# A change to a kernel

A Trainium2 kernel in raw Bass. Each change is traced through the code before it is run; then its result is given, and at the end why.

## The inputs

The reference program's inputs, by name, type and shape:

~~~text
x: float32 [8, 56, 128]
ctx_1024: float32 [8, 1500, 128]
L0_xattn_sa_ln_g: float32 [128]
L0_xattn_sa_ln_b: float32 [128]
L0_xattn_sa_in_w: float32 [384, 128]
L0_xattn_sa_in_b: float32 [384]
L0_xattn_sa_out_w: float32 [128, 128]
L0_xattn_sa_out_b: float32 [128]
L0_xattn_ca_q_ln_g: float32 [128]
L0_xattn_ca_q_ln_b: float32 [128]
L0_xattn_ca_kv_ln_g: float32 [128]
L0_xattn_ca_kv_ln_b: float32 [128]
L0_xattn_ca_in_w: float32 [384, 128]
L0_xattn_ca_in_b: float32 [384]
L0_xattn_ca_out_w: float32 [128, 128]
L0_xattn_ca_out_b: float32 [128]
L0_xattn_moe_ln_g: float32 [128]
L0_xattn_moe_ln_b: float32 [128]
L0_xattn_router_w: float32 [8, 128]
L0_xattn_router_b: float32 [8]
L0_xattn_e_fc1_w: float32 [8, 512, 128]
L0_xattn_e_fc1_b: float32 [8, 512]
L0_xattn_e_fc2_w: float32 [8, 128, 512]
L0_xattn_e_fc2_b: float32 [8, 128]
L1_xattn_Wq: float32 [128, 128]
L1_xattn_bq: float32 [128]
L1_xattn_Wk: float32 [128, 128]
L1_xattn_bk: float32 [128]
L1_xattn_Wv: float32 [128, 128]
L1_xattn_bv: float32 [128]
L1_xattn_Wo: float32 [128, 128]
L1_xattn_bo: float32 [128]
L1_xattn_ln_gamma: float32 [128]
L1_xattn_ln_beta: float32 [128]
~~~

## The kernel

This version passes the check below. Parts that the changes do not touch are left out, as marked.

~~~python
from contextlib import ExitStack
import numpy as np
import concourse.bass as bass
from concourse import mybir
ALU = mybir.AluOpType
ACT = mybir.ActivationFunctionType
AX = mybir.AxisListType
F32 = mybir.dt.float32
BF16 = mybir.dt.bfloat16
B, L, D, T = 8, 56, 128, 1500
H, DH = 16, 8
E, DFF = 8, 512
EPS = 1e-5
N = B * L
TT, TP = 4, 112
PAIRS = H // 2
PR = 2 * DH
K_PART = (0, 0, 0, 1, 1, 2)
Q_PART = (0, 1, 2, 0, 1, 0)
TERMS = len(K_PART)
SROWS = TERMS * PR
MROWS = 2
KROWS = SROWS + MROWS
PC = 2 * L
KC = 125
NCH = T // KC
STEPS = NCH
HSTEP = STEPS // 2
TPAD = KC * (NCH - 1) + 128
THIRD = T // 3
CPT = NCH // 3
VW = 9
VCOLS = 160
SCALE = float(DH) ** -0.5
TILES = PAIRS * 3
CPE = DFF // D
WB = 3
N_LN = 5
RB0, TRI0 = 3 * D, 3 * D + E
K_STEP, V_STEP, BACK_STEP, MX_STEP, FORTH_STEP, CTX_STEP = 1, 4, 5, 7, 8, STEPS - 3
def tiles_of_step():
    per = (2, 3, 3, 2, 2, 2, 2, 2, 2, 1, 1, 2)
    at = [sum(per[:k]) for k in range(STEPS + 1)]
    assert at[-1] == TILES and at[MX_STEP] >= TILES // 2
    return [range(at[k], at[k + 1]) for k in range(STEPS)]
STEP_TILES = tiles_of_step()
class Unit:
    def __init__(self, s, it, c):
        self.s, self.it, self.c = s, it, c
        self.par = c % 2
        self.u = c if it is None else it * 2 + c
    def __add__(self, d):
        return Unit(self.s, self.it, self.c + d)
    def exists(self):
        return self.it is not None or 0 <= self.c < B
    def count(self, per, off):
        base = (B * self.s + self.c) * per + off
        return base if self.it is None else self.it * (2 * per) + base
    def pass_par_count(self, per, off):
        base = self.c // 2 * per + off
        return base if self.it is None else self.it * per + base
    def par_count(self, per, off):
        base = (B // 2 * self.s + self.c // 2) * per + off
        return base if self.it is None else self.it * per + base
def wait(eng, sem, value):
    if not isinstance(value, int) or value > 0:
        eng.wait_ge(sem, value)
def run_windows(eng, s, window):
    window(Unit(s, None, 0))
    with eng.Fori(0, 2) as it:
        window(Unit(s, it, 1))
        window(Unit(s, it, 2))
    for u in range(5, B):
        window(Unit(s, None, u))
def build_kernel(nc, x_in, ctx_in, ctxT_in, watt_in, vec_in, rows_in, rwT_in, w1T_in, w2T_in, b2_in,
                 ident_in, out):
    with ExitStack() as ctx:
        def sb(name, shape, dt=F32):
            return ctx.enter_context(nc.sbuf_tensor(name, shape, dt))
        def sem(name):
            return ctx.enter_context(nc.semaphore(name))
        ST = ctx.enter_context(nc.psum_tensor("ST", [128, 2, 2, 512], F32))
        SM = ctx.enter_context(nc.psum_tensor("SM", [128, 2, 512], F32))
        PO = ctx.enter_context(nc.psum_tensor("PO", [128, 512], F32))
        MI = ctx.enter_context(nc.psum_tensor("MI", [128, 512], F32))
        ident = sb("ident", [128, 128])
        identb = sb("identb", [128, 128], BF16)
        vec = sb("vec", [128, 3 * WB + 2 * N_LN + E * CPE])
        rows = sb("rows", [TP, 3 * D + E + E * E])
        watt = sb("watt", [128, 3, 4, 128])
        rwT = sb("rwT", [128, E])
        b2 = sb("b2", [E, 128])
# ... lines 93 to 117 left out
        PT = sb("PT", [128, 2, 2, 4 * PC])
        po = sb("po", [128, 2 * PC])
        on = sb("on", [L, 2, H, DH])
        rden = sb("rden", [L, H])
        attnT = sb("attnT", [128, N])
        mxp = sb("mxp", [PC, PAIRS, 3])
        nmx = sb("nmx", [PC, 4])
        mparts = sb("mparts", [PC, MROWS, 4], BF16)
        mrow = sb("mrow", [MROWS * 4, 2, PC], BF16)
# ... lines 127 to 149 left out
        def bias_q(layer):
            return vec[:, WB * layer:WB * layer + 1]
        def bias_k(layer):
            return vec[:, WB * layer + 1:WB * layer + 2]
        def bias_v(layer):
            return vec[:, WB * layer + 2:WB * layer + 3]
        def ln_vec(n, which):
            at = 3 * WB + 2 * n + which
            return vec[:, at:at + 1]
        LN_SA, LN_CAQ, LN_CAKV, LN_MOE, LN_L1 = range(N_LN)
        X_LN = (LN_SA, LN_CAQ, LN_MOE, LN_L1)
# ... lines 161 to 169 left out
        lnt_full, hT_ready, qp_full, qf_ready, qp_read, qr_ready, q2_ready, qsplit_ready = (
            sem("lnt_full"), sem("hT_ready"), sem("qp_full"), sem("qf_ready"), sem("qp_read"),
            sem("qr_ready"), sem("q2_ready"), sem("qsplit_ready"))
# ... lines 173 to 188 left out
        xt_full, xt_evac, kp_full, k_evac, kr_done, k2_done, k3_done, vp_full, v_evac = (
            sem("xt_full"), sem("xt_evac"), sem("kp_full"), sem("k_evac"), sem("kr_done"), sem("k2_done"),
            sem("k3_done"), sem("vp_full"), sem("v_evac"))
        kst_loaded = [[sem(f"kst_loaded{h}{p}") for p in range(2)] for h in range(2)]
        qst_ready, sm_full, sm_red, nmx_ready, m1_ready, mparts_ready, mx_full, mx_evac = (
            sem("qst_ready"), sem("sm_full"), sem("sm_red"), sem("nmx_ready"), sem("m1_ready"),
            sem("mparts_ready"), sem("mx_full"), sem("mx_evac"))
        shift_loaded = [[sem(f"shift_loaded{h}{p}") for p in range(2)] for h in range(2)]
        st_full, exp_done, pv_done, po_evac, pot_full, rden_ready, norm_done, ont_full, ont_evac = (
            sem("st_full"), sem("exp_done"), sem("pv_done"), sem("po_evac"), sem("pot_full"),
            sem("rden_ready"), sem("norm_done"), sem("ont_full"), sem("ont_evac"))
# ... lines 200 to 208 left out
        def _(sp):
            sp.dma_start(xt[:], x_in.rearrange("(t p) d -> p t d", p=TP)).then_inc(ld_x, 16)
            sp.dma_start(ident[:], ident_in).then_inc(ld_x, 16)
            sp.dma_start(vec[:], vec_in).then_inc(ld_vec, 16)
            sp.dma_start(watt[:], watt_in.rearrange("l w i o -> i l w o")).then_inc(ld_w, 16)
            def load_ctx(n):
                if n.it is not None or n.c >= 2:
                    sp.wait_ge(xt_full, (n + -2).count(3, 3))
                src = ctx_in[bass.ds(n.u, 1)].rearrange("a (p c) d -> (a p) c d", c=NCH)
                sp.dma_start(cx[n.par][:], src).then_inc(ld_ctx[n.par], 16)
            def load_xT(n):
                sp.wait_ge(vp_full, (n + -2).count(3, 3))
                src = ctxT_in[bass.ds(n.u, 1)].rearrange("a d t -> (a d) t")
                sp.dma_start(xT[n.par][:], src).then_inc(ld_xT[n.par], 16)
# ... lines 223 to 227 left out
            def load_expert(e, j):
                sp.dma_start(w1s[j], w1T_in[bass.ds(e, 1)].rearrange("a i f -> (a i) f")).then_inc(ld_exp[j], 16)
                sp.dma_start(w2s[j], w2T_in[bass.ds(e, 1)].rearrange("a f c d -> (a f) c d")).then_inc(ld_exp[j], 16)
            def load_qall(n):
                sp.wait_ge(qsplit_ready, n + 1)
                for t in range(TERMS):
                    for hh in range(2):
                        dst = qall[t * PR + hh * DH:t * PR + (hh + 1) * DH, :, hh, :]
                        src = qsplit[hh * 64:(hh + 1) * 64, Q_PART[t], :]
                        sp.dma_start(dst, src).then_inc(qall_loaded, 16)
            sp.wait_ge(consts_ready, 1)
            for stack in kst:
                width = stack.shape[2]
                sp.dma_start(stack[SROWS:KROWS], ones_rows[:, 0:width].unsqueeze(1).broadcast_to(
                    [MROWS, PAIRS, width])).then_inc(ld_ones, 16)
            load_qall(0)
            sp.wait_ge(sa_ksplit, 1)
# ... lines 245 to 251 left out
            def restack(n, half):
                split = n.count(3, 3) if n.it is None else sp.to_reg(n.count(3, 3))
                if n.s or n.it is not None or n.c >= 2:
                    sp.wait_ge(st_full, (n + -2).count(STEPS, HSTEP * (half + 1)))
                sp.wait_ge(k3_done, split)
                for t in range(TERMS):
                    sp.dma_start(kst[n.par][t * PR:(t + 1) * PR, 4 * half:4 * half + 4, 0:T],
                                 ksplit[n.par][64 * half:64 * half + 64, K_PART[t], :]
                                 ).then_inc(kst_loaded[half][n.par], 16)
            def shift(n, half):
                sp.wait_ge(mx_evac, n.count(2, half + 1))
                sp.dma_start(qst[n.par][SROWS:KROWS, 4 * half:4 * half + 4, :], mrow[:, half, :]
                             ).then_inc(shift_loaded[half][n.par], 16)
            def window(n):
                if n.s == 0 and (n + 3).exists():
                    load_ctx(n + 3)
                if (n + 1).exists():
                    restack(n + 1, 1)
                shift(n, 1)
                if n.s == 1 and (n + 3).exists():
                    load_xT(n + 3)
                if (n + 1).exists():
                    shift(n + 1, 0)
                if (n + 2).exists():
                    restack(n + 2, 0)
# ... lines 277 to 317 left out
            def token_rstd(n):
                pool.wait_ge(xvar_ready, n + 1)
                nc.gpsimd.tensor_tensor(xrstd[:], xvar[:], half_neg[0:TP, 0:TT], ALU.pow).then_inc(xrstd_ready, 1)
            def ctx_rstd(n):
                pool.wait_ge(cvar_ready, n.count(1, 1))
                nc.gpsimd.tensor_tensor(crstd[:], cvar[:], half_neg[0:KC, 0:NCH], ALU.pow).then_inc(crstd_ready, 1)
            def k_rest(n, i):
                wait(pool, k3_done, n.count(3, i - 2))
                pool.wait_ge(k_evac, n.count(6, 2 * i + 2))
                c = slice(THIRD * i, THIRD * (i + 1))
                nc.gpsimd.tensor_tensor(kr[:, c], kf[:, c], ksplit[n.par][:, 0, c], ALU.subtract).then_inc(kr_done, 1)
            def k_third_part(n, i):
                pool.wait_ge(k2_done, n.count(3, i + 1))
                c = slice(THIRD * i, THIRD * (i + 1))
                nc.gpsimd.tensor_tensor(ksplit[n.par][:, 2, c], kr[:, c], ksplit[n.par][:, 1, c],
                                        ALU.subtract).then_inc(k3_done, 1)
            def k_parts(n, ln_unit):
                k_rest(n, 0)
                k_rest(n, 1)
                k_third_part(n, 0)
                k_rest(n, 2)
                k_third_part(n, 1)
                k_third_part(n, 2)
                if ln_unit is not None:
                    ctx_rstd(ln_unit)
            def window(n):
                ln_unit = n + 3 if n.s == 0 and (n + 3).exists() else None
                if (n + 2).exists():
                    k_parts(n + 2, ln_unit)
# ... lines 347 to 371 left out
        def _(act):
            def evac_sa_v():
                for i in range(2):
                    act.wait_ge(sa_vp_full, i + 1)
                    if i == 0:
                        act.wait_ge(consts_ready, 2)
                    dst = vaug_sa[:, 4 * i:4 * i + 4, 0:H * VW].rearrange("k b (h c) -> k b h c", c=VW)[:, :, :, 0:DH]
                    nc.scalar.activation(dst, MI[0:L, :].rearrange("k (b h c) -> k b h c", b=4, c=DH),
                                         ACT.Copy).then_inc(sa_v_evac, 1)
            def evac_xT(n, thirds=range(3)):
                for i in thirds:
                    act.wait_ge(xt_full, n.count(3, i + 1))
                    if i == 0 and (n.it is not None or n.c >= 2):
                        act.wait_ge(vp_full, (n + -2).count(3, 3))
                    nc.scalar.activation(xT[n.par][:, THIRD * i:THIRD * (i + 1)], MI[:, 0:THIRD], ACT.Identity,
                                         bias=ln_vec(LN_CAKV, 1), scale=ln_vec(LN_CAKV, 0)).then_inc(xt_evac, 1)
            def evac_k(n, i):
                act.wait_ge(kp_full, n.count(3, i + 1))
                if i == 0:
                    for half in range(2):
                        wait(act, kst_loaded[half][n.par], n.par_count(16 * TERMS, 0))
                wait(act, kr_done, n.count(3, i - 2))
                c = slice(THIRD * i, THIRD * (i + 1))
                nc.scalar.activation(kf[:, c], MI[:, 0:THIRD], ACT.Identity, bias=bias_k(n.s + 1)).then_inc(k_evac, 1)
                nc.scalar.activation(ksplit[n.par][:, 0, c], MI[:, 0:THIRD], ACT.Identity,
                                     bias=bias_k(n.s + 1)).then_inc(k_evac, 1)
            def evac_v(n, i):
                act.wait_ge(vp_full, n.count(3, i + 1))
                if i == 0:
                    if n.s == 0 and n.it is None and n.c < 2:
                        act.wait_ge(consts_ready, 3)
                    else:
                        act.wait_ge(pv_done, (n + -2).count(STEPS, STEPS))
                dst = vaug[n.par][:, CPT * i:CPT * (i + 1), 0:H * VW].rearrange(
                    "k b (h c) -> k b h c", c=VW)[:, :, :, 0:DH]
                nc.scalar.activation(dst, MI[0:KC, :].rearrange("k (b h c) -> k b h c", b=CPT, c=DH),
                                     ACT.Copy).then_inc(v_evac, 1)
            def evac_mx(n, half):
                act.wait_ge(mx_full, n.count(2, half + 1))
                prev = n + -1
                if n.s or n.it is not None or n.c >= 1:
                    act.wait_ge(shift_loaded[half][prev.par], prev.par_count(16, 16))
                nc.scalar.activation(mrow[:, half, :], MI[:].bitcast(BF16)[0:MROWS * 4, 0:PC], ACT.Copy
                                     ).then_inc(mx_evac, 1)
            def exp_step(n, k):
                act.wait_ge(st_full, n.count(STEPS, k + 1))
                wait(act, pv_done, n.count(STEPS, k - 1))
                nc.scalar.activation(PT[:, k % 2], ST[:, k % 2, :, 0:4 * PC], ACT.Exp, scale=SCALE
                                     ).then_inc(exp_done, 1)
            def evac_po(n):
                act.wait_ge(pv_done, n.count(STEPS, STEPS))
                nc.scalar.activation(po[:], PO[:, 0:2 * PC], ACT.Copy).then_inc(po_evac, 1)
            def evac_on(n):
                act.wait_ge(ld_vec, 64)
                act.wait_ge(ont_full, n.count(1, 1))
                nc.scalar.activation(attnT[:, bass.ds(n.u * L, L)], MI[:, 0:L], ACT.Identity,
                                     bias=bias_v(n.s + 1)).then_inc(ont_evac, 1)
            def window(n):
                for k in range(STEPS):
                    exp_step(n, k)
                    if k == 0 and (n + -1).exists():
                        evac_po(n + -1)
                    if k == 0:
                        evac_mx(n, 1)
                    if k == MX_STEP and (n + 1).exists():
                        evac_mx(n + 1, 0)
                    if 0 <= k - K_STEP < 3 and (n + 2).exists():
                        evac_k(n + 2, k - K_STEP)
                    if 0 <= k - V_STEP < 3 and (n + 1).exists():
                        evac_v(n + 1, k - V_STEP)
                    if k == FORTH_STEP and (n + -1).exists():
                        evac_on(n + -1)
                    if 0 <= k - CTX_STEP < 3 and n.s == 0 and (n + 3).exists():
                        evac_xT(n + 3, (k - CTX_STEP,))
            def finish_pass(s):
                last = Unit(s, None, B - 1)
                evac_po(last)
                evac_on(last)
            act.wait_ge(ld_vec, 64)
            evac_sa_v()
# ... lines 452 to 455 left out
            act.wait_ge(sa_mx_full, 1)
            nc.scalar.activation(mrow_sa[:], MI[:].bitcast(BF16)[:, 0:PC], ACT.Copy).then_inc(sa_mx_evac, 1)
            for i in range(3):
                evac_v(u0, i)
            evac_xT(u1)
            for b in range(B + 3):
# ... lines 462 to 466 left out
                if 0 <= b - 1 < B:
                    act.wait_ge(sa_pv, b)
                    wait(act, sa_pot, b - 1)
                    nc.scalar.activation(po[:], PO[:, 0:2 * PC], ACT.Copy).then_inc(sa_po, 1)
                if 0 <= b - 3 < B:
                    act.wait_ge(sa_ont, b - 2)
# ... lines 473 to 489 left out
            def gelus(it):
                for i in range(2 * CPE):
                    act.wait_ge(ld_vec, 64)
                    act.wait_ge(fc1_full, it * (2 * CPE) + (i + 1))
                    if not isinstance(it, int) or i >= CPE:
                        act.wait_ge(fc2_step, it * (2 * CPE) + (i + 1 - CPE))
                    c = i % CPE
                    nc.scalar.activation(h1[:, c], ST[:, c // 2, c % 2, 0:N], ACT.Gelu,
                                         bias=vec[:, bass.ds(it * (2 * CPE) + (B1_AT + i), 1)]).then_inc(gelu_done, 1)
            gelus(0)
            with act.Fori(1, E // 2) as it:
# ... lines 501 to 505 left out
        def _(dve):
# ... lines 507 to 532 left out
            def split_q(n):
# ... lines 534 to 536 left out
                nc.vector.tensor_scalar(qf[:], MI[:, 0:N], bias_q(n), None, ALU.add).then_inc(qf_ready, 1)
                nc.vector.tensor_scalar(qsplit[:, 0], MI[:, 0:N], bias_q(n), None, ALU.add).then_inc(qp_read, 1)
                dve.wait_ge(qf_ready, n + 1)
                dve.wait_ge(qp_read, n + 1)
                nc.vector.tensor_tensor(qr[:], qf[:], qsplit[:, 0], ALU.subtract).then_inc(qr_ready, 1)
                dve.wait_ge(qr_ready, n + 1)
# ... lines 543 to 545 left out
            def split_k_sa():
                dve.wait_ge(sa_kp_full, 1)
                dve.wait_ge(qsplit_ready, 1)
                nc.vector.tensor_scalar(qf[:], MI[:, 0:N], bias_k(0), None, ALU.add).then_inc(sa_kf, 1)
                nc.vector.tensor_scalar(ks_sa[:, 0], MI[:, 0:N], bias_k(0), None, ALU.add).then_inc(sa_kp_read, 1)
                dve.wait_ge(sa_kf, 1)
                dve.wait_ge(sa_kp_read, 1)
                nc.vector.tensor_tensor(qr[:], qf[:], ks_sa[:, 0], ALU.subtract).then_inc(sa_kr, 1)
                dve.wait_ge(sa_kr, 1)
                nc.vector.tensor_copy(ks_sa[:, 1], qr[:]).then_inc(sa_k2, 1)
                dve.wait_ge(sa_k2, 1)
                nc.vector.tensor_tensor(ks_sa[:, 2], qr[:], ks_sa[:, 1], ALU.subtract).then_inc(sa_ksplit, 1)
            def ctx_stats(n, chunks):
                if chunks[0] == 0:
                    dve.wait_ge(ld_ctx[n.par], n.par_count(16, 16))
                for c in chunks:
                    last = nc.vector.bn_stats(cstat[:, c], cx[n.par][:, c])
                if chunks[-1] == NCH - 1:
                    last.then_inc(cstat_ready, 1)
            def ctx_aggregate(n):
                for c in range(NCH):
                    last = nc.vector.bn_aggr(cmv[:, c], cstat[:, c])
                last.then_inc(cmv_ready, 1)
                dve.wait_ge(cmv_ready, n.count(1, 1))
                nc.vector.tensor_scalar(cvar[:], cmv[:, :, 1], EPS, None, ALU.add).then_inc(cvar_ready, 1)
            def ctx_normalise(n, thirds=range(3)):
                dve.wait_ge(crstd_ready, n.count(1, 1))
                for i in thirds:
                    for c in range(CPT * i, CPT * (i + 1)):
                        last = nc.vector.tensor_scalar(cx[n.par][:, c], cx[n.par][:, c], cmv[:, c, 0:1],
                                                       crstd[:, c:c + 1], ALU.subtract, ALU.mult)
                    last.then_inc(cn_ready, 1)
            def k_second_part(n, i):
                dve.wait_ge(kr_done, n.count(3, i + 1))
                c = slice(THIRD * i, THIRD * (i + 1))
                nc.vector.tensor_copy(ksplit[n.par][:, 1, c], kr[:, c]).then_inc(k2_done, 1)
            def reduce_tile(n, j):
                dve.wait_ge(sm_full, n.count(TILES, j + 1))
                nc.vector.tensor_reduce(mxp[:, j // 3, j % 3:j % 3 + 1], SM[0:PC, j % 2, 0:THIRD], AX.X,
                                        ALU.max).then_inc(sm_red, 1)
            def max_parts(n, half):
                dve.wait_ge(sm_red, n.count(TILES, TILES // 2 * (half + 1)))
                nc.vector.tensor_reduce(nmx[:], mxp[:, 4 * half:4 * half + 4], AX.X, ALU.max, negate=True
                                        ).then_inc(nmx_ready, 1)
                wait(dve, mx_full, n.count(2, half))
                dve.wait_ge(nmx_ready, n.count(2, half + 1))
                nc.vector.tensor_copy(mparts[:, 0], nmx[:]).then_inc(m1_ready, 1)
                dve.wait_ge(m1_ready, n.count(2, half + 1))
                nc.vector.tensor_tensor(mparts[:, 1], nmx[:], mparts[:, 0], ALU.subtract).then_inc(mparts_ready, 1)
            def copy_q(par, u):
                src = qall[0:SROWS, :, :, bass.ds(u * L, L)].rearrange("r p h q -> r (p h) q")
                return nc.vector.tensor_copy(qst[par][0:SROWS].rearrange("r p (h q) -> r (p h) q", h=2), src)
            def place_q(n):
                if n.s == 0 and n.it is None and n.c == 0:
                    dve.wait_ge(qall_loaded, 16 * 2 * TERMS * 2)
                if n.s == 1 and n.it is None and n.c == 0:
                    dve.wait_ge(qall_loaded, 16 * 2 * TERMS * 3)
                if n.s or n.it is not None or n.c >= 2:
                    dve.wait_ge(st_full, (n + -2).count(STEPS, STEPS))
                copy_q(n.par, n.u).then_inc(qst_ready, 1)
            def normalise(full, rden_sem, done, full_at, rden_at, par):
                dve.wait_ge(full, full_at)
                heads = MI[0:L, :].rearrange("q (h x) -> q h x", x=32)
                nc.vector.reciprocal(rden[:], heads[:, :, DH]).then_inc(rden_sem, 1)
                dve.wait_ge(rden_sem, rden_at)
                nc.vector.tensor_tensor(on[:, par], heads[:, :, 0:DH],
                                        rden[:].unsqueeze(2).broadcast_to([L, H, DH]), ALU.mult).then_inc(done, 1)
            def normalise_unit(n):
                normalise(pot_full, rden_ready, norm_done, n.count(1, 1), n.count(1, 1), n.par)
            def add_projection(n):
                dve.wait_ge(op_full, n + 1)
                nc.vector.tensor_tensor(xt[:], xt[:], MI[0:TP, :].rearrange("p (t d) -> p t d", t=TT), ALU.add
                                        ).then_inc(x_proj, 1)
                dve.wait_ge(x_proj, n + 1)
                bo = rows[:, D * n:D * (n + 1)].unsqueeze(1).broadcast_to([TP, TT, D])
                nc.vector.tensor_tensor(xt[:], xt[:], bo, ALU.add).then_inc(x_added, 1)
            def window(n):
                nxt, k_unit = n + 1, n + 2
                ln_unit = n + 3 if n.s == 0 and (n + 3).exists() else None
                if nxt.exists():
                    place_q(nxt)
                else:
                    max_parts(n, 1)
                for k in range(STEPS):
                    if nxt.exists():
                        first, rest = STEP_TILES[k][0], STEP_TILES[k][1:]
                        if k == 6 and ln_unit is not None:
                            dve.wait_ge(cstat_ready, ln_unit.count(1, 1))
                        reduce_tile(nxt, first)
                        if k == 0:
                            max_parts(n, 1)
                    if k == BACK_STEP and (n + -1).exists():
                        normalise_unit(n + -1)
                    if nxt.exists():
                        for j in rest:
                            reduce_tile(nxt, j)
                        if TILES // 2 - 1 in STEP_TILES[k]:
                            max_parts(nxt, 0)
                    if 0 <= k - K_STEP - 1 < 3 and k_unit.exists():
                        k_second_part(k_unit, k - K_STEP - 1)
                    if ln_unit is not None:
                        if k in (3, 4, 5):
                            ctx_stats(ln_unit, range(4 * (k - 3), 4 * (k - 2)))
                        if k == 6:
                            ctx_aggregate(ln_unit)
                        if k in (8, 9, 10):
                            ctx_normalise(ln_unit, (k - 8,))
            every = range(NCH)
            u0, u1 = Unit(0, None, 0), Unit(0, None, 1)
            token_ln(0)
            nc.vector.tensor_copy(identb[:], ident[:]).then_inc(identb_ready, 1)
            split_q(0)
            split_k_sa()
# ... lines 659 to 669 left out
            for b in range(B):
                dve.wait_ge(sa_sm_full, b + 1)
                nc.vector.tensor_reduce(nmx_sa[:, :, b], SM[0:PC, b % 2, 0:N].rearrange("q (p k) -> q p k", p=PAIRS),
                                        AX.X, ALU.max, negate=True).then_inc(sa_red, 1)
                if b + 2 < B:
                    copy_q(b % 2, b + 2).then_inc(sa_qst, 1)
# ... lines 676 to 711 left out
            add_projection(0)
            token_ln(1)
            split_q(1)
            def start_pass(s):
                first = Unit(s, None, 0)
                place_q(first)
                for j in range(TILES):
                    reduce_tile(first, j)
                    if j == TILES // 2 + 1:
                        max_parts(first, 0)
            def finish_pass(s):
                normalise_unit(Unit(s, None, B - 1))
                add_projection(s + 1)
# ... lines 725 to 772 left out
            def add_experts(it):
                for j in range(2):
                    dve.wait_ge(fc2_step, it * (2 * CPE) + (j + 1) * CPE)
                    wait(dve, expert_added, it * 2 + j)
                    for t in range(TT):
                        last = nc.vector.scalar_tensor_tensor(
                            out=xt[:, t], in0=SM[0:TP, j, D * t:D * (t + 1)], scalar=gates[:, t, bass.ds(it * 2 + j, 1)],
                            in1=xt[:, t], op0=ALU.mult, op1=ALU.add)
                    last.then_inc(expert_added, 1)
# ... lines 782 to 790 left out
        def _(pe):
            mm = nc.tensor.matmul
            def misc_free(prev):
                if prev is not None:
                    pe.wait_ge(*prev)
            def transpose_tokens(n, prev):
                misc_free(prev)
                pe.wait_ge(xn_ready, n + 1)
                for t in range(TT):
                    last = nc.tensor.transpose(MI[:, TP * t:TP * (t + 1)], xn[:, t], ident[0:TP, 0:TP])
                last.then_inc(lnt_full, 1)
                return hT_ready, n + 1
            def project_q(n, ln):
                pe.wait_ge(hT_ready, ln + 1)
                mm(MI[:, 0:N], watt[:, n, 0], hT[:], start=True, stop=True).then_inc(qp_full, 1)
                return qp_read, n + 1
            def project_out(n, prev, done):
                misc_free(prev)
                pe.wait_ge(*done)
                for t in range(TT):
                    last = mm(MI[0:TP, D * t:D * (t + 1)], attnT[:, TP * t:TP * (t + 1)], watt[:, n, 3],
                              start=True, stop=True)
                last.then_inc(op_full, 1)
                return x_added, n + 1
            def transpose_ctx(n, i, prev):
                misc_free(prev)
                pe.wait_ge(cn_ready, n.count(3, i + 1))
                for c in range(CPT):
                    last = nc.tensor.transpose(MI[:, KC * c:KC * (c + 1)], cx[n.par][:, CPT * i + c],
                                               ident[0:KC, 0:KC])
                last.then_inc(xt_full, 1)
                return xt_evac, n.count(3, i + 1)
            def project_k(n, i, prev):
                misc_free(prev)
                if n.s == 0:
                    pe.wait_ge(xt_evac, n.count(3, i + 1))
                else:
                    pe.wait_ge(ld_xT[n.par], n.pass_par_count(16, 16))
                mm(MI[:, 0:THIRD], watt[:, n.s + 1, 1], xT[n.par][:, THIRD * i:THIRD * (i + 1)],
                   start=True, stop=True).then_inc(kp_full, 1)
                return k_evac, n.count(6, 2 * i + 2)
            def project_v(n, i, prev):
                misc_free(prev)
                if i == 0 and n.s == 0:
                    pe.wait_ge(xt_evac, n.count(3, 3))
                for c in range(CPT):
                    at = KC * (CPT * i + c)
                    last = mm(MI[0:KC, D * c:D * (c + 1)], xT[n.par][:, at:at + KC], watt[:, n.s + 1, 2],
                              start=True, stop=True)
                last.then_inc(vp_full, 1)
                return v_evac, n.count(3, i + 1)
            def transpose_max(n, half, prev):
                misc_free(prev)
                pe.wait_ge(mparts_ready, n.count(2, half + 1))
                nc.tensor.transpose(MI[:].bitcast(BF16)[0:MROWS * 4, 0:PC], mparts[:].rearrange("q m p -> q (m p)"),
                                    identb[0:PC, 0:PC]).then_inc(mx_full, 1)
                return mx_evac, n.count(2, half + 1)
            def transpose_po():
                for half in range(2):
                    for hh in range(2):
                        at = 256 * half + (128 - VW) * hh
                        last = mm(MI[0:L, at:at + 128], po[:, PC * half + L * hh:PC * half + L * (hh + 1)],
                                  ident[:], start=True, stop=True, skip_group_check=True)
                return last
            def output_back(n, prev):
                misc_free(prev)
                pe.wait_ge(po_evac, n.count(1, 1))
                transpose_po().then_inc(pot_full, 1)
                return norm_done, n.count(1, 1)
            def output_forth(n, prev):
                misc_free(prev)
                pe.wait_ge(norm_done, n.count(1, 1))
                mm(MI[:, 0:L], on[:, n.par].rearrange("q h d -> q (h d)"), ident[0:L, 0:L], start=True, stop=True
                   ).then_inc(ont_full, 1)
                return ont_evac, n.count(1, 1)
            def scores(n, k):
                half = k // HSTEP
                if k % HSTEP == 0:
                    pe.wait_ge(shift_loaded[half][n.par], n.par_count(16, 16))
                wait(pe, exp_done, n.count(STEPS, k - 1))
                for cc in range(2):
                    at = KC * (2 * (k % HSTEP) + cc)
                    for p in range(4):
                        last = mm(ST[:, k % 2, cc, PC * p:PC * (p + 1)], kst[n.par][:, 4 * half + p, at:at + 128],
                                  qst[n.par][:, 4 * half + p], start=True, stop=True)
                last.then_inc(st_full, 1)
            def max_tile(n, j):
                if j == 0:
                    pe.wait_ge(qst_ready, n.count(1, 1))
                    pe.wait_ge(kst_loaded[0][n.par], n.par_count(16 * TERMS, 16 * TERMS))
                if j == TILES // 2:
                    pe.wait_ge(kst_loaded[1][n.par], n.par_count(16 * TERMS, 16 * TERMS))
                wait(pe, sm_red, n.count(TILES, j - 1))
                at = THIRD * (j % 3)
                mm(SM[0:PC, j % 2, 0:THIRD], qst[n.par][0:SROWS, j // 3], kst[n.par][0:SROWS, j // 3, at:at + THIRD],
                   start=True, stop=True).then_inc(sm_full, 1)
            def values(n, k):
                half = k // HSTEP
                pe.wait_ge(exp_done, n.count(STEPS, k + 1))
                if k == 0:
                    wait(pe, po_evac, n.count(1, 0))
                if k < HSTEP:
                    pe.wait_ge(v_evac, n.count(3, (2 * k + 1) // CPT + 1))
                for cc in range(2):
                    c = 2 * (k % HSTEP) + cc
                    for p in range(4):
                        at = 2 * VW * (4 * half + p)
                        last = mm(PO[32 * p:32 * p + 32, PC * half:PC * (half + 1)], vaug[n.par][:, c, at:at + 32],
                                  PT[0:KC, k % 2, cc, PC * p:PC * (p + 1)], start=(k == 0 and cc == 0),
                                  stop=(k % HSTEP == HSTEP - 1 and cc == 1), skip_group_check=True)
                last.then_inc(pv_done, 1)
            def window(n):
                nxt, k_unit, prv = n + 1, n + 2, n + -1
                ln_unit = n + 3 if n.s == 0 and (n + 3).exists() else None
                if not prv.exists():
                    prev = (mx_evac, n.count(2, 1))
                elif n.s == 0 and k_unit.exists():
                    prev = (xt_evac, k_unit.count(3, 3))
                else:
                    pe.wait_ge(v_evac, n.count(3, 3))
                    prev = (ont_evac, n.count(1, -1))
                for k in range(STEPS):
                    scores(n, k)
                    tiles = list(STEP_TILES[k]) if nxt.exists() else []
                    if tiles:
                        max_tile(nxt, tiles[0])
                    if k == MX_STEP and nxt.exists():
                        prev = transpose_max(nxt, 0, prev)
                    if k == BACK_STEP and prv.exists():
                        prev = output_back(prv, prev)
                    if k:
                        values(n, k - 1)
                    elif prv.exists():
                        values(prv, STEPS - 1)
                    for j in tiles[1:-1]:
                        max_tile(nxt, j)
                    if 0 <= k - K_STEP < 3 and k_unit.exists():
                        prev = project_k(k_unit, k - K_STEP, prev)
                    if 0 <= k - V_STEP < 3 and nxt.exists():
                        prev = project_v(nxt, k - V_STEP, prev)
                    if k == FORTH_STEP and prv.exists():
                        prev = output_forth(prv, prev)
                    if 0 <= k - CTX_STEP < 3 and ln_unit is not None:
                        prev = transpose_ctx(ln_unit, k - CTX_STEP, prev)
                    if len(tiles) > 1:
                        max_tile(nxt, tiles[-1])
                    if k == 0:
                        prev = transpose_max(n, 1, prev)
                return prev
            u0, u1 = Unit(0, None, 0), Unit(0, None, 1)
            pe.wait_ge(ld_x, 32)
            prev = transpose_tokens(0, None)
            pe.wait_ge(ld_w, 16)
            prev = project_q(0, 0)
            misc_free(prev)
            mm(MI[:, 0:N], watt[:, 0, 1], hT[:], start=True, stop=True).then_inc(sa_kp_full, 1)
            prev = (sa_kp_read, 1)
            for i in range(2):
                misc_free(prev)
                for c in range(4):
                    b = 4 * i + c
# ... lines 952 to 956 left out
            pe.wait_ge(consts_ready, 1)
            mm(MI[:, 0:4], mean_w[:], wabs[:], start=True, stop=True).then_inc(gam_full, 1)
            prev = (gam_ready, 1)
            for i in range(3):
# ... lines 961 to 979 left out
            for i in range(3):
                prev = transpose_ctx(u1, i, prev)
            pe.wait_ge(sa_shift, 16 * MROWS)
            pe.wait_ge(ld_ones, 32)
            pe.wait_ge(consts_ready, 2)
            for b in range(B + 3):
# ... lines 986 to 1009 left out
                if 0 <= b - 3 < B:
                    misc_free(prev)
                    pe.wait_ge(sa_norm, b - 2)
                    nc.tensor.transpose(MI[:, 0:L], on[:, (b - 3) % 2].rearrange("q h d -> q (h d)"),
                                        ident[0:L, 0:L]).then_inc(sa_ont, 1)
                    prev = (sa_att, b - 2)
            for i in range(3):
                prev = project_k(u1, i, prev)
            for i in range(3):
                prev = transpose_ctx(u0 + 2, i, prev)
            prev = project_out(0, prev, (sa_att, B))
            prev = transpose_tokens(1, prev)
            prev = project_q(1, 1)
            def start_pass(s, prev):
                first = Unit(s, None, 0)
                for j in range(TILES):
                    max_tile(first, j)
                    if j == TILES - 4:
                        prev = transpose_max(first, 0, prev)
            def finish_pass(s):
                last = Unit(s, None, B - 1)
                values(last, STEPS - 1)
                prev = output_back(last, (ont_evac, last.count(1, 0)))
                return output_forth(last, prev)
            start_pass(0, prev)
            run_windows(pe, 0, window)
            prev = finish_pass(0)
            prev = project_out(1, prev, (ont_evac, B))
            v0 = Unit(1, None, 0)
            pe.wait_ge(wq_ready, 1)
            for i in range(3):
                prev = project_k(v0, i, prev)
            prev = transpose_tokens(2, prev)
            misc_free(prev)
            for t in range(TT):
                last = mm(MI[0:TP, E * t:E * (t + 1)], hT[:, TP * t:TP * (t + 1)], rwT[:], start=True, stop=True)
            last.then_inc(rt_full, 1)
            prev = (lg_ready, 1)
# ... lines 1048 to 1060 left out
            def experts(it):
                def fc1(i):
                    j, c = i // CPE, i % CPE
                    if c == 0:
                        pe.wait_ge(ld_exp[j], it * 32 + 32)
                    if not isinstance(it, int) or i >= CPE:
                        pe.wait_ge(gelu_done, it * (2 * CPE) + (i + 1 - CPE))
                    mm(ST[:, c // 2, c % 2, 0:N], w1s[j][:, D * c:D * (c + 1)], hT[:], start=True, stop=True
                       ).then_inc(fc1_full, 1)
                def fc2(i):
                    j, c = i // CPE, i % CPE
                    pe.wait_ge(gelu_done, it * (2 * CPE) + (i + 1))
                    if c == 0 and not isinstance(it, int):
                        pe.wait_ge(expert_added, it * 2 + (j - 1))
                    for t in range(TT):
                        last = mm(SM[0:TP, j, D * t:D * (t + 1)], h1[:, c, TP * t:TP * (t + 1)], w2s[j][:, c],
                                  start=(c == 0 and t == 0), stop=(c == CPE - 1), skip_group_check=True)
                    last.then_inc(fc2_step, 1)
                fc1(0)
                for i in range(2 * CPE):
                    if i + 1 < 2 * CPE:
                        fc1(i + 1)
                    fc2(i)
            experts(0)
            with pe.Fori(1, E // 2) as it:
                experts(it)
            prev = transpose_tokens(3, (b2_added, 1))
            prev = project_q(2, 3)
            start_pass(1, prev)
            run_windows(pe, 1, window)
            prev = finish_pass(1)
            project_out(2, prev, (ont_evac, 2 * B))
def _orders():
    n = np.arange(D)
    q_order = (n % PAIRS) * PR + n // PAIRS
    k_order = ((n // 64) * 4 + n % 4) * PR + n % 64 // 4
    half, member, pair, dim = n // 64, n // 32 % 2, n // 8 % 4, n % 8
    o_order = (8 * half + 2 * pair + member) * DH + dim
    return q_order, k_order, o_order
def kernel(**inputs):
    import concourse.bacc as _bacc
# ... lines 1102 to 1104 left out
    def attention(wq, wk, wv, wo):
        return np.stack([wq.T[:, q_order], wk.T[:, k_order], wv.T, wo.T[o_order]])
# ... lines 1107 to 1118 left out
    before = np.tril(np.ones((E, E), np.float32), -1)
# ... lines 1120 to 1135 left out
    for name, array in arrays.items():
        feeds[f"in_{name}"] = np.ascontiguousarray(array)
        args.append(nc.dram_tensor(f"in_{name}", array.shape, F32, kind="ExternalInput").ap())
    args.append(nc.dram_tensor("out_x", (N, D), F32, kind="ExternalOutput").ap())
# ... lines 1140 to 1143 left out
~~~

## The check

Each version is built for the chip and then run in the instruction-level simulator with its race detector on. The run must end, and the outputs must be finite and agree with the reference within bounds. A version can fail by a data race, a semaphore race, a deadlock, NaN or inf, wrong values, a read of memory that it has not written, or a refusal by the build. The simulator fills memory that was never written with NaN and refuses most reads of bytes that still belong to an earlier tile.

## Change 1, to the kernel above

~~~diff
--- before.py
+++ after.py
@@ -37,9 +37,9 @@
 WB = 3
 N_LN = 5
 RB0, TRI0 = 3 * D, 3 * D + E
-K_STEP, V_STEP, BACK_STEP, MX_STEP, FORTH_STEP, CTX_STEP = 1, 4, 5, 7, 8, STEPS - 3
+K_STEP, BACK_STEP, V_STEP, MX_STEP, FORTH_STEP, CTX_STEP = 0, 3, 4, 6, 7, STEPS - 3
 def tiles_of_step():
-    per = (2, 3, 3, 2, 2, 2, 2, 2, 2, 1, 1, 2)
+    per = (2, 3, 3, 3, 2, 2, 2, 2, 1, 1, 1, 2)
     at = [sum(per[:k]) for k in range(STEPS + 1)]
     assert at[-1] == TILES and at[MX_STEP] >= TILES // 2
     return [range(at[k], at[k + 1]) for k in range(STEPS)]
@@ -83,6 +83,8 @@
         SM = ctx.enter_context(nc.psum_tensor("SM", [128, 2, 512], F32))
         PO = ctx.enter_context(nc.psum_tensor("PO", [128, 512], F32))
         MI = ctx.enter_context(nc.psum_tensor("MI", [128, 512], F32))
+        MX = [ST[0:MROWS * 4, k % 2, 0, 4 * PC:4 * PC + L].bitcast(BF16) for k in (MX_STEP, 1)]
+        OT = ST[:, FORTH_STEP % 2, 1, 4 * PC:4 * PC + L]
         ident = sb("ident", [128, 128])
         identb = sb("identb", [128, 128], BF16)
         vec = sb("vec", [128, 3 * WB + 2 * N_LN + E * CPE])
@@ -411,7 +413,7 @@
                 prev = n + -1
                 if n.s or n.it is not None or n.c >= 1:
                     act.wait_ge(shift_loaded[half][prev.par], prev.par_count(16, 16))
-                nc.scalar.activation(mrow[:, half, :], MI[:].bitcast(BF16)[0:MROWS * 4, 0:PC], ACT.Copy
+                nc.scalar.activation(mrow[:, half, :], MX[half], ACT.Copy
                                      ).then_inc(mx_evac, 1)
             def exp_step(n, k):
                 act.wait_ge(st_full, n.count(STEPS, k + 1))
@@ -424,23 +426,23 @@
             def evac_on(n):
                 act.wait_ge(ld_vec, 64)
                 act.wait_ge(ont_full, n.count(1, 1))
-                nc.scalar.activation(attnT[:, bass.ds(n.u * L, L)], MI[:, 0:L], ACT.Identity,
+                nc.scalar.activation(attnT[:, bass.ds(n.u * L, L)], OT, ACT.Identity,
                                      bias=bias_v(n.s + 1)).then_inc(ont_evac, 1)
             def window(n):
                 for k in range(STEPS):
+                    if k == 1:
+                        evac_mx(n, 1)
+                    if k == MX_STEP and (n + 1).exists():
+                        evac_mx(n + 1, 0)
+                    if k == FORTH_STEP and (n + -1).exists():
+                        evac_on(n + -1)
                     exp_step(n, k)
                     if k == 0 and (n + -1).exists():
                         evac_po(n + -1)
-                    if k == 0:
-                        evac_mx(n, 1)
-                    if k == MX_STEP and (n + 1).exists():
-                        evac_mx(n + 1, 0)
                     if 0 <= k - K_STEP < 3 and (n + 2).exists():
                         evac_k(n + 2, k - K_STEP)
                     if 0 <= k - V_STEP < 3 and (n + 1).exists():
                         evac_v(n + 1, k - V_STEP)
-                    if k == FORTH_STEP and (n + -1).exists():
-                        evac_on(n + -1)
                     if 0 <= k - CTX_STEP < 3 and n.s == 0 and (n + 3).exists():
                         evac_xT(n + 3, (k - CTX_STEP,))
             def finish_pass(s):
@@ -622,9 +624,7 @@
             def window(n):
                 nxt, k_unit = n + 1, n + 2
                 ln_unit = n + 3 if n.s == 0 and (n + 3).exists() else None
-                if nxt.exists():
-                    place_q(nxt)
-                else:
+                if not nxt.exists():
                     max_parts(n, 1)
                 for k in range(STEPS):
                     if nxt.exists():
@@ -637,6 +637,8 @@
                     if k == BACK_STEP and (n + -1).exists():
                         normalise_unit(n + -1)
                     if nxt.exists():
+                        if k == STEPS - 1 and k_unit.exists():
+                            place_q(k_unit)
                         for j in rest:
                             reduce_tile(nxt, j)
                         if TILES // 2 - 1 in STEP_TILES[k]:
@@ -715,6 +717,7 @@
             def start_pass(s):
                 first = Unit(s, None, 0)
                 place_q(first)
+                place_q(first + 1)
                 for j in range(TILES):
                     reduce_tile(first, j)
                     if j == TILES // 2 + 1:
@@ -839,12 +842,10 @@
                               start=True, stop=True)
                 last.then_inc(vp_full, 1)
                 return v_evac, n.count(3, i + 1)
-            def transpose_max(n, half, prev):
-                misc_free(prev)
+            def transpose_max(n, half):
                 pe.wait_ge(mparts_ready, n.count(2, half + 1))
-                nc.tensor.transpose(MI[:].bitcast(BF16)[0:MROWS * 4, 0:PC], mparts[:].rearrange("q m p -> q (m p)"),
+                nc.tensor.transpose(MX[half], mparts[:].rearrange("q m p -> q (m p)"),
                                     identb[0:PC, 0:PC]).then_inc(mx_full, 1)
-                return mx_evac, n.count(2, half + 1)
             def transpose_po():
                 for half in range(2):
                     for hh in range(2):
@@ -857,12 +858,10 @@
                 pe.wait_ge(po_evac, n.count(1, 1))
                 transpose_po().then_inc(pot_full, 1)
                 return norm_done, n.count(1, 1)
-            def output_forth(n, prev):
-                misc_free(prev)
+            def output_forth(n):
                 pe.wait_ge(norm_done, n.count(1, 1))
-                mm(MI[:, 0:L], on[:, n.par].rearrange("q h d -> q (h d)"), ident[0:L, 0:L], start=True, stop=True
+                mm(OT, on[:, n.par].rearrange("q h d -> q (h d)"), ident[0:L, 0:L], start=True, stop=True
                    ).then_inc(ont_full, 1)
-                return ont_evac, n.count(1, 1)
             def scores(n, k):
                 half = k // HSTEP
                 if k % HSTEP == 0:
@@ -874,6 +873,12 @@
                         last = mm(ST[:, k % 2, cc, PC * p:PC * (p + 1)], kst[n.par][:, 4 * half + p, at:at + 128],
                                   qst[n.par][:, 4 * half + p], start=True, stop=True)
                 last.then_inc(st_full, 1)
+                if k == 1:
+                    transpose_max(n, 1)
+                if k == MX_STEP and (n + 1).exists():
+                    transpose_max(n + 1, 0)
+                if k == FORTH_STEP and (n + -1).exists():
+                    output_forth(n + -1)
             def max_tile(n, j):
                 if j == 0:
                     pe.wait_ge(qst_ready, n.count(1, 1))
@@ -903,21 +908,16 @@
                 nxt, k_unit, prv = n + 1, n + 2, n + -1
                 ln_unit = n + 3 if n.s == 0 and (n + 3).exists() else None
                 if not prv.exists():
-                    prev = (mx_evac, n.count(2, 1))
+                    prev = (qp_read, n.s + 2)
                 elif n.s == 0 and k_unit.exists():
                     prev = (xt_evac, k_unit.count(3, 3))
                 else:
-                    pe.wait_ge(v_evac, n.count(3, 3))
-                    prev = (ont_evac, n.count(1, -1))
+                    prev = (v_evac, n.count(3, 3))
                 for k in range(STEPS):
                     scores(n, k)
                     tiles = list(STEP_TILES[k]) if nxt.exists() else []
                     if tiles:
                         max_tile(nxt, tiles[0])
-                    if k == MX_STEP and nxt.exists():
-                        prev = transpose_max(nxt, 0, prev)
-                    if k == BACK_STEP and prv.exists():
-                        prev = output_back(prv, prev)
                     if k:
                         values(n, k - 1)
                     elif prv.exists():
@@ -926,16 +926,14 @@
                         max_tile(nxt, j)
                     if 0 <= k - K_STEP < 3 and k_unit.exists():
                         prev = project_k(k_unit, k - K_STEP, prev)
+                    if k == BACK_STEP and prv.exists():
+                        prev = output_back(prv, prev)
                     if 0 <= k - V_STEP < 3 and nxt.exists():
                         prev = project_v(nxt, k - V_STEP, prev)
-                    if k == FORTH_STEP and prv.exists():
-                        prev = output_forth(prv, prev)
                     if 0 <= k - CTX_STEP < 3 and ln_unit is not None:
                         prev = transpose_ctx(ln_unit, k - CTX_STEP, prev)
                     if len(tiles) > 1:
                         max_tile(nxt, tiles[-1])
-                    if k == 0:
-                        prev = transpose_max(n, 1, prev)
                 return prev
             u0, u1 = Unit(0, None, 0), Unit(0, None, 1)
             pe.wait_ge(ld_x, 32)
@@ -1020,18 +1018,19 @@
             prev = project_out(0, prev, (sa_att, B))
             prev = transpose_tokens(1, prev)
             prev = project_q(1, 1)
-            def start_pass(s, prev):
+            def start_pass(s):
                 first = Unit(s, None, 0)
                 for j in range(TILES):
                     max_tile(first, j)
                     if j == TILES - 4:
-                        prev = transpose_max(first, 0, prev)
+                        transpose_max(first, 0)
             def finish_pass(s):
                 last = Unit(s, None, B - 1)
                 values(last, STEPS - 1)
-                prev = output_back(last, (ont_evac, last.count(1, 0)))
-                return output_forth(last, prev)
-            start_pass(0, prev)
+                prev = output_back(last, (v_evac, last.count(3, 3)))
+                output_forth(last)
+                return prev
+            start_pass(0)
             run_windows(pe, 0, window)
             prev = finish_pass(0)
             prev = project_out(1, prev, (ont_evac, B))
@@ -1086,7 +1085,7 @@
                 experts(it)
             prev = transpose_tokens(3, (b2_added, 1))
             prev = project_q(2, 3)
-            start_pass(1, prev)
+            start_pass(1)
             run_windows(pe, 1, window)
             prev = finish_pass(1)
             project_out(2, prev, (ont_evac, 2 * B))
~~~

### Trace

1. The hunks, in order.
 - Constants: K_STEP 0, BACK 3, V 4, MX 6, FORTH 7. `per` is redistributed.
 - New PSUM views: `MX` (ST columns 448:504 as BF16, 8 partitions) and `OT` (ST columns 448:504, 128 partitions).
 - ACT: `evac_mx` reads `MX[half]` and `evac_on` reads `OT`. Both now run before `exp_step`, at k=1, 6 and 7.
 - DVE: `place_q` leaves the window head, runs for `k_unit` at k=11, and start_pass places two units (qst, qst_ready).
 - PE: `transpose_max` and `output_forth` lose `prev` and run inside `scores`. `output_back` moves after `project_k`. Window-head and finish_pass `prev` values change.

2. Shapes. 4*PC = 448 and 448+56 = 504, inside the 512 columns of one bank. `MX` is [8,56] F32, or [8,112] BF16, matching the transpose of mparts [112,8]. It starts on a 4-byte boundary with an even count, the form in which a 2-byte PE transpose lands each element correctly according to the Trainium skill's PSUM page. MX[0] is bank (0,0) and MX[1] bank (1,0). OT is bank (1,1), [128,56], matching `on` (56 by 128) against ident[0:56,0:56]. ACT reads BF16 from PSUM and writes SBUF, which is legal.

3. Does a start flag in the shared bank spoil anything? `scores` uses start=True, stop=True everywhere in ST. The PSUM page says that clearing affects bits and not data, and no sum stays open there, so the 0:448 columns survive.

4. Bank conflict at k=1: `last.then_inc(st_full, 1)` fires, then PE writes MX[1] in bank (1,0). Could exp(n,1) read that bank meanwhile? ACT first executes `evac_mx(n, 1)`, waiting on mx_full for n.count(2,2), and only then exp_step(n,1). Its preceding exp(n,0) reads parity 0. At k=6, mx_full is the (n+1,0) count and exp(5) uses parity 1. At k=7, ont_full gates evac_on before exp(7), and exp(6) uses parity 0. Each new write is completed before ACT enters that parity.

5. The reverse direction: inside the windows PE no longer waits on mx_evac or ont_evac. scores(n,k+2) waits exp_done for n.count(12,k+1), an increment of exp(n,k), which follows the evacuation on ACT's strict FIFO. Thus scores(n,3) follows evac_mx(n,1), and scores(n,8) follows evac_mx(n+1,0). Ordered.

6. Start of a pass: transpose_max(first,0) writes bank (0,0) outside scores. For s=0, PE has waited sa_att B in project_out, behind the self-attention work. For s=1, fc2 waited for every gelu_done. The ACT call for this first half is in left-out lines (501–505) or nearby. scores(first,0) waits shift_loaded[0], which follows mx_evac, so PE does not re-enter the bank early.

7. Tile schedule: prefixes are 0,2,5,8,11,13,15,17,19,20,21,22,24. The total is 24 and at[6]=15≥12. Tile 11 falls in step 4, so max_parts(nxt,0) precedes the k=6 transpose. It waits mx_full for nxt.count(2,0), which is transpose (n,1) at k=1; mparts is free.

8. Can PE and DVE block at k=0/1? DVE reduces tile 0, then max_parts(n,1) waits mx_full n.count(2,1), from window n-1 step 6. PE issues tile 0, values(prv,11), project_k(n+2,0), tile 1, scores(n,1), then waits for mparts_ready. ACT does exp(n,0), evac_po, evac_k, then evac_mx. Tile 1 needs sm_red only 24u+0. project_k waits for evacuations of the previous window. Nothing waits on a later item.

9. Step 3: PE issues tile 8, values(n,2), tile 9 (needs eight reductions, tiles 0..7), output_back, tile 10. DVE reduces 8, then waits pot_full, then reduces 9 and 10. Tile 9 does not need tile 8's reduction, so output_back is reached. Its norm_done then frees MI for project_v at k=4.

10. Step 6: scores(n,6) needs shift(n,1), released by mx_evac from k=1. SP's restack(n+1,1) before that needs k3_done of the previous window. In pass 1 load_xT(n+3) waits vp_full for n+1, posted at k=6, after shift(n,1). shift(n+1,0) comes later and is needed first by scores(n+1,0). No cycle.

11. MI ownership at window heads. n=0: last user is project_q, and `(qp_read, n.s + 2)` is 2 for s=0 and 3 for s=1, equal to project_q(1,1) and project_q(2,3). n=1..5 in pass 0: transpose_ctx(n+2) was last, so xt_evac is correct. n=6,7 and all later units of pass 1: project_v(n,2) was last, so v_evac n.count(3,3) is correct. Window 7 has output_back(6); output_forth(6) at k=7 waits norm_done before finish_pass writes MI again. finish_pass returns norm_done(last), which suits project_out, itself waiting ont_evac 8 or 16.

12. evac_k at k=0 overwrites ksplit[par]. It waits kst_loaded of both halves at par_count(96,0), meaning restack(n,·) has landed; restack(n,1) was issued in window n-1. kr_done guards kf. DVE's k_second_part at k=1..3 waits kr_done, fed by ACT steps 0..2. Pool's order is intact.

13. qst: does the earlier copy overwrite live rows? At window n, k=11, place_q(n+2) waits st_full n.count(12,12), hence all scores and older max tiles of n. PE posts this before tile 22 and needs only earlier reductions. DVE takes tile 22 first. The loop places 3,4 then 5,6; window 0 places 2 and window 5 places 7, so qst_ready reaches 8. Pass 1's first needs 9.

14. place_q(first+1) for s=0 has no st_full wait. Self-attention used qst[1]; however DVE passed op_full in add_projection(0), which PE posts after all its self-attention reads. qall_loaded at 384 was waited for unit 0. For s=1, unit 1 waits (8-1)*12+12 = 96, all pass-0 scores.

15. Other reuse: `on[par]` is rewritten after pot_full(n), later in PE order than output_forth(n-2), and matmuls complete in order. po is rewritten after pv_done(n), behind output_back(n-1). In finish_pass, OT is written after values(last,11) waited exp_done, so bank (1,1) is idle.

16. Weighing: no fault was met. The riskiest new access is the PE write of OT and MX into the bank that exp_step(n,k) reads; it is closed by ACT's evac call, with its mx_full or ont_full wait, standing ahead of that exp, and by the exp_done wait in the return direction. Residual doubt lies in left-out start-of-pass lines and the bitcast of a sliced view, on which the Trainium skill does not say. A pass is forecast.

Verdict before the run: it passes the check (chance of passing: 87 in 100).

### Result

The version passed the check.

## Why change 1 passed

A near version failed with a data race:

~~~text
PsumBankConflict: PSUM bank conflict (core 0): Activation READ(ST) and the earlier PE WRITE(ST) both use PSUM bank 2, partitions 0-31, and nothing orders them: the earlier instruction is PE instruction #416 and engine Activation is only synchronized with PE instructions through #412.
Prior Instruction I-4500 :  PE Matmult out=[dt.float32@ST_set+1360:[[2048, 128], [1, 112]]] in=[dt.bfloat16@qst0_set+336:[[896, 98], [1, 112]], dt.bfloat16@kst0_set+4759:[[12024, 98], [1, 128]]] start_tensor_calc=True stop_tensor_calc=True tile_size=(128, 128) tile_position=(0, 0) 
[cut]
~~~

From that version to this one:

~~~diff
--- before.py
+++ after.py
@@ -868,4 +868,10 @@
                     pe.wait_ge(shift_loaded[half][n.par], n.par_count(16, 16))
                 wait(pe, exp_done, n.count(STEPS, k - 1))
+                for cc in range(2):
+                    at = KC * (2 * (k % HSTEP) + cc)
+                    for p in range(4):
+                        last = mm(ST[:, k % 2, cc, PC * p:PC * (p + 1)], kst[n.par][:, 4 * half + p, at:at + 128],
+                                  qst[n.par][:, 4 * half + p], start=True, stop=True)
+                last.then_inc(st_full, 1)
                 if k == 1:
                     transpose_max(n, 1)
@@ -874,10 +880,4 @@
                 if k == FORTH_STEP and (n + -1).exists():
                     output_forth(n + -1)
-                for cc in range(2):
-                    at = KC * (2 * (k % HSTEP) + cc)
-                    for p in range(4):
-                        last = mm(ST[:, k % 2, cc, PC * p:PC * (p + 1)], kst[n.par][:, 4 * half + p, at:at + 128],
-                                  qst[n.par][:, 4 * half + p], start=True, stop=True)
-                last.then_inc(st_full, 1)
             def max_tile(n, j):
                 if j == 0:
~~~

Most exposed is the new sharing of an ST bank: ACT reads `MX[half]` or `OT` where PE has just written that step's scores. What keeps it right is the position in `scores`: all eight matmuls and `last.then_inc(st_full, 1)` stand before `transpose_max` and `output_forth`. The Trainium skill's TensorE page states that matmuls complete in program order, so `mx_full` or `ont_full` also proves the step's scores complete. In the return direction, scores two steps later wait for `exp_done`, which follows the evacuation on ACT.

The near version issued the transpose first. Its `mx_full` then let ACT read while PE wrote scores to the same bank.

The message fits. ST offset 1360 is 2*512 + 336, so bank 2, p=3. The kst offset 4759 is 3*1503 + 250, so half 0, k=1, cc=0. PE instructions #413 to #416 are four, the four pairs of cc=0, so #412 is likely the transpose and the Activation read likely `evac_mx(n, 1)`. The columns differ (448:504 against 336:448), yet the rule counts the bank and partitions. The message and the skill's PSUM page both state it. On a chip the near version would risk `PSUM_COLLISION` (not run).

The trace in hindsight. The forecast was right. Step 4 decided it: it puts the `st_full` increment before the write of MX[1] and ACT's evacuation before exp(n,1). It leaves unsaid that `mx_full` covers the scores only because they are issued first and PE completes in order; the near version turns on exactly that. Step 5 closes the return direction: `scores(n,3)` waits for exp_done 12u+2, given by exp(n,1).

Recounted: tile prefixes ending 22, 24; qall_loaded 384; st_full 96 for unit 1 of pass 1. Step 6 rested on left-out lines for ACT's first-half call. The pass settles, for the simulator, that doubt and step 16's doubt about the bitcast view.

To carry over. When a small result moves into a PSUM bank that another stream also fills, check that the increment its reader waits on comes after every PE write to that bank and its partitions, even at disjoint columns, and that the next writer waits for that reader.
